# Wait ahead of the Vector engine's PSUM reads in the node phase of a raw-Bass GNN layer

A Trainium2 kernel in raw Bass, reviewed for correctness before it was run.

## The reference

~~~python
import numpy as np
import jax
import jax.numpy as jnp
def _softmax(x, axis=-1):
    return jax.nn.softmax(x, axis=axis)
def _gelu(x):
    return jax.nn.gelu(x, approximate=True)
def _silu(x):
    return jax.nn.silu(x)
def _sigmoid(x):
    return jax.nn.sigmoid(x)
def _layernorm(x, axis=-1, eps=1e-05):
    m = jnp.mean(x, axis=axis, keepdims=True)
    v = jnp.var(x, axis=axis, keepdims=True)
    return (x - m) / jnp.sqrt(v + eps)
def _scatter_add(tgt, idx, src, axis=0):
    return tgt.at[idx].add(src)
def _segment_sum(src, seg, n):
    return jax.ops.segment_sum(src, seg, n)
kernel_name = 'mk_gnn_preln_d1_gnn_r8_f166b4'
def setup_inputs(seed: int=0):
    np.random.seed(seed)
    _w = jnp.asarray
    def _rec_inputs():
        import jax
        import jax.numpy as jnp
        _gk = jax.random.key(seed)
        x = -0.000202 + 1 * jax.random.normal(jax.random.fold_in(_gk, 1), (12500, 64), jnp.float32)
        src = jax.random.randint(jax.random.fold_in(_gk, 2), (400000,), 0, 12500, jnp.int32)
        dst = jnp.minimum((12500 * jax.random.uniform(jax.random.fold_in(_gk, 3), (400000,)) ** 2.0).astype(jnp.int32), 99999)
        _o = jnp.argsort(dst, stable=True)
        src = src[_o]
        dst = dst[_o]
        edge_attr_16 = 0.000283511 + 1.00007 * jax.random.normal(jax.random.fold_in(_gk, 11), (400000, 16), jnp.float32)
        return (x, src, dst, edge_attr_16)
    x, src, dst, edge_attr_16 = _rec_inputs()
    def _L0_gnn_setup():
        import jax, jax.numpy as jnp
        import numpy as np
        N_NODES = 12500
        N_EDGES = 150000
        HIDDEN = 64
        EDGE_DIM = 16
        LN_EPS = 1e-06
        key = jax.random.key(seed)
        ks = jax.random.split(key, 10)
        node_features = jax.random.normal(ks[0], (N_NODES, HIDDEN), dtype=jnp.float32)
        edge_index = jax.random.randint(ks[1], (2, N_EDGES), 0, N_NODES, dtype=jnp.int64)
        edge_features = jax.random.normal(ks[2], (N_EDGES, EDGE_DIM), dtype=jnp.float32)
        s1 = 1.0 / np.sqrt(HIDDEN + EDGE_DIM)
        W1 = jax.random.normal(ks[3], (HIDDEN + EDGE_DIM, HIDDEN), dtype=jnp.float32) * s1
        b1 = jnp.zeros((HIDDEN,), dtype=jnp.float32)
        s2 = 1.0 / np.sqrt(HIDDEN)
        W2 = jax.random.normal(ks[4], (HIDDEN, HIDDEN), dtype=jnp.float32) * s2
        b2 = jnp.zeros((HIDDEN,), dtype=jnp.float32)
        s3 = 1.0 / np.sqrt(2 * HIDDEN)
        W3 = jax.random.normal(ks[5], (2 * HIDDEN, HIDDEN), dtype=jnp.float32) * s3
        b3 = jnp.zeros((HIDDEN,), dtype=jnp.float32)
        ln_scale = jnp.ones((HIDDEN,), dtype=jnp.float32)
        ln_bias = jnp.zeros((HIDDEN,), dtype=jnp.float32)
        return {'node_features': node_features, 'edge_features': edge_features, 'edge_index': edge_index, 'W1': W1, 'b1': b1, 'W2': W2, 'b2': b2, 'W3': W3, 'b3': b3, 'ln_scale': ln_scale, 'ln_bias': ln_bias}
    _L0_gnn_all = _L0_gnn_setup()
    _L0_gnn_in = {k: v for k, v in _L0_gnn_all.items() if k in ('W1', 'b1', 'W2', 'b2', 'W3', 'b3', 'ln_scale', 'ln_bias')}
    del _L0_gnn_all
    return {'x': x, 'src': src, 'dst': dst, 'edge_attr_16': edge_attr_16, 'L0_gnn_W1': _L0_gnn_in['W1'], 'L0_gnn_b1': _L0_gnn_in['b1'], 'L0_gnn_W2': _L0_gnn_in['W2'], 'L0_gnn_b2': _L0_gnn_in['b2'], 'L0_gnn_W3': _L0_gnn_in['W3'], 'L0_gnn_b3': _L0_gnn_in['b3'], 'L0_gnn_ln_scale': _L0_gnn_in['ln_scale'], 'L0_gnn_ln_bias': _L0_gnn_in['ln_bias']}
def reference(x, src, dst, edge_attr_16, L0_gnn_W1, L0_gnn_b1, L0_gnn_W2, L0_gnn_b2, L0_gnn_W3, L0_gnn_b3, L0_gnn_ln_scale, L0_gnn_ln_bias):
    import jax
    import jax.numpy as jnp
    def _L0_gnn_ref(node_features, edge_features, edge_index, W1, b1, W2, b2, W3, b3, ln_scale, ln_bias):
        import jax, jax.numpy as jnp
        import numpy as np
        N_NODES = 12500
        N_EDGES = 150000
        HIDDEN = 64
        EDGE_DIM = 16
        LN_EPS = 1e-06
        src, dst = (edge_index[0], edge_index[1])
        src_feat = node_features[src]
        msg = jnp.concatenate([src_feat, edge_features], axis=-1)
        msg = jax.nn.gelu(msg @ W1 + b1)
        msg = msg @ W2 + b2
        agg = jax.ops.segment_sum(msg, dst, num_segments=node_features.shape[0])
        upd = jnp.concatenate([node_features, agg], axis=-1)
        h = upd @ W3 + b3
        mu = jnp.mean(h, axis=-1, keepdims=True)
        var = jnp.mean(jnp.square(h - mu), axis=-1, keepdims=True)
        h = (h - mu) * jax.lax.rsqrt(var + LN_EPS) * ln_scale + ln_bias
        h = jax.nn.gelu(h)
        return h + node_features
    edge_index = jnp.stack([src, dst])
    h = jnp.maximum(_layernorm(x, axis=-1), 0.0)
    x = x + _L0_gnn_ref(h, edge_attr_16, edge_index, L0_gnn_W1, L0_gnn_b1, L0_gnn_W2, L0_gnn_b2, L0_gnn_W3, L0_gnn_b3, L0_gnn_ln_scale, L0_gnn_ln_bias)
    return x
_drawn_inputs = setup_inputs
def setup_inputs(seed=0):
    import zlib
    import numpy as np
    out = dict(_drawn_inputs(seed))
    spreads = {'L0_gnn_b1': (0.0, 0.1),
     'L0_gnn_b2': (0.0, 0.1),
     'L0_gnn_b3': (0.0, 0.773),
     'L0_gnn_ln_scale': (1.0, 0.2),
     'L0_gnn_ln_bias': (0.0, 0.1)}
    factors = {}
    for name, (base, spread) in spreads.items():
        noise = np.random.default_rng([zlib.crc32(name.encode()), seed]).standard_normal(out[name].shape)
        drawn = base * np.exp(spread * noise) if base else spread * noise
        out[name] = jnp.asarray(drawn.astype(out[name].dtype))
    for name, factor in factors.items():
        out[name] = (out[name] * factor).astype(out[name].dtype)
    return out
~~~

## The kernel before

This version failed with a data race:

~~~text
PsumBankConflict: PSUM bank conflict (core 0): Activation READ(psum) and the earlier DVE READ(psum) both use PSUM bank 2, partitions 0-31, and nothing orders them: the earlier instruction is DVE instruction #55 and engine Activation is only synchronized with DVE instructions through #52. Two engines may not access one 2048-byte PSUM bank within the same 32-partition quadrant at the same time, reads included and whether or not their bytes overlap (here partitions 0-124 on DVE and 0-124 on Activation): the bank is one single-ported RAM per partition and the hardware does not arbitrate. On trn2 the NEFF runs to completion and NRT reports TRAINIUM_NC_ERROR_TYPE_PSUM_COLLISION (NRT_EXEC_COMPLETED_WITH_ERR, code 1004), a colliding read can return corrupted data and a colliding Activation or DVE write is mostly dropped; measured for every pairing of a PE write, an Activation read or write and a DVE read or write in one block, clean across quadrants and across banks. Order the two with a semaphore wait, or put them on different banks. (neuron-cc's scheduler fences such pairs, in a pass concourse does not run; Tile serializes the accesses to each PSUM bank.)
Prior Instruction I-1184 : DVE TensorTensor out=[dt.float32@hq_set+64:[[6400, 125], [128, 5], [1, 64]]] in=[dt.float32@psum_set+1216:[[4096, 125], [256, 5], [1, 64]], dt.float32@b3_c_set:[[64, 125], [0, 5], [1, 64]]] op=AluOpType.add  update:S[q_copied]++1
[cut]
~~~

~~~python
from contextlib import ExitStack
import concourse.bass as bass
from concourse import mybir
F32 = mybir.dt.float32
I32 = mybir.dt.int32
ALU = mybir.AluOpType
ACT = mybir.ActivationFunctionType
AX = mybir.AxisListType
P = 128
T = 5
SLOTS = 5
W = 64
NP = 125
MAIN_P = 120
PAIRS = 5
UNIT = 4
UNITS = 5
BANK = 512
LN1_EPS = 1e-5
LN2_EPS = 1e-6
def gnn_layer(nc, x, src_t, dst_t, edge_t, w1, b1, w2_t, b2, w3, b3, ln_scale, ln_bias, out):
    N, H = x.shape
    NCH, KE, _ = edge_t.shape
    D = KE // T
    NT = NCH * T
    ROUNDS = NCH // SLOTS
    NJ = N // NP
    BJ = 2 * PAIRS
    NB = NJ // BJ
    FJ = UNIT * UNITS
    FB = NJ // FJ
    Q = max(d for d in range(1, P + 1) if NCH % d == 0)
    QS = NCH // Q
    SHIFT = W.bit_length() - 1
    assert NCH % SLOTS == 0 and NJ % (2 * BJ) == 0 and NJ % FJ == 0 and QS <= 8 and NCH <= 2 * BANK
    table = nc.dram_tensor("table", (N, H), F32, kind="Internal").ap()
    x_v = x.rearrange("(p j) h -> p (j h)", p=NP)
    table_v = table.rearrange("(p j) h -> p (j h)", p=NP)
    out_v = out.rearrange("(p j) h -> p (j h)", p=NP)
    parts = [(0, MAIN_P), (MAIN_P, NP)]
    with ExitStack() as ctx:
        def sb(name, shape, dt=F32):
            return ctx.enter_context(nc.sbuf_tensor(name, shape, dt))
        def sem(name):
            return ctx.enter_context(nc.semaphore(name))
        xr = sb("xr", [NP, NJ * H])
        hq = sb("hq", [NP, NJ * H])
        h_blk = sb("h_blk", [NP, 2, BJ * H])
        hT = sb("hT", [P, 2, PAIRS, NP])
        t_blk = sb("t_blk", [NP, 2, BJ * H])
        sq = sb("sq", [NP, 2, BJ * H])
        mean = sb("mean", [NP, NJ])
        total = sb("total", [NP, NJ])
        var = sb("var", [NP, NJ])
        std = sb("std", [NP, NJ])
        rstd = sb("rstd", [NP, NJ])
        w_edge = sb("w_edge", [KE + 1, T * H])
        w_node = sb("w_node", [P, 4 * H])
        w3a = sb("w3a", [2 * H, H])
        w3b = sb("w3b", [H, H])
        w3c = sb("w3c", [2 * H, H])
        w3bc = sb("w3bc", [H, H])
        w2b = sb("w2b", [H, H + 1])
        w_agg = sb("w_agg", [H + 1, H])
        wsum = sb("wsum", [P, 4])
        b3_row = sb("b3_row", [NP, H])
        b3_c = sb("b3_c", [NP, H])
        scale_row = sb("scale_row", [NP, H])
        bias_row = sb("bias_row", [NP, H])
        eps = sb("eps", [NP, 2])
        ident = sb("ident", [P, P])
        iota = sb("iota", [P, W])
        ones = sb("ones", [1, P])
        src_all = sb("src_all", [P, NT + SLOTS * T], I32)
        dst_all = sb("dst_all", [P, NT], I32)
        rel = dst_all[:].bitcast(F32)
        idx = sb("idx", [P, SLOTS, T], I32)
        edge = sb("edge", [KE + 1, SLOTS, P])
        rows = sb("rows", [P, SLOTS, T * H])
        msg = sb("msg", [P, T, H + 1])
        hot = sb("hot", [P, T, W])
        sums = sb("sums", [H + 1, N + W])
        lo_p = sb("lo_p", [P, NCH])
        hi_p = sb("hi_p", [P, NCH])
        lo_q = sb("lo_q", [Q, QS])
        hi_q = sb("hi_q", [Q, QS])
        span_q = sb("span_q", [Q, QS], I32)
        shift_q = sb("shift_q", [Q, QS], I32)
        count_q = sb("count_q", [Q, QS])
        lo_row = sb("lo_row", [1, NCH])
        count_row = sb("count_row", [1, NCH])
        zero_row = sb("zero_row", [1, NCH])
        base_tab = sb("base_tab", [1, NCH], I32)
        first_tab = sb("first_tab", [1, NCH + 1], I32)
        agg_in = sb("agg_in", [H + 1, UNITS, UNIT, NP])
        psum = ctx.enter_context(nc.psum_tensor("psum", [P, 8 * BANK], F32))
        def bank(b, n=1):
            return psum[:, b * BANK:(b + n) * BANK]
        ps_hT = bank(0, 2).rearrange("p (i n) -> p i n", n=P)
        ps_out = [bank(2, 3).rearrange("p (i n) -> p i n", n=4 * H), bank(5, 3).rearrange("p (i n) -> p i n", n=4 * H)]
        ps_lo = bank(2, 2).rearrange("p (i n) -> p i n", n=P)
        ps_hi = bank(4, 2).rearrange("p (i n) -> p i n", n=P)
        ps_base = bank(6, 2)
        ps_edge = bank(0)
        ps_seg = bank(1)
        ps_wagg = bank(0)
        ps_upd = [bank(2 + u) for u in range(UNITS)]
        x_landed = [sem(f"x_landed{s}") for s in range(2)]
        w_landed, dst_landed, src_landed = sem("w_landed"), sem("dst_landed"), sem("src_landed")
        table_stored = [sem(f"table_stored{s}") for s in range(2)]
        edge_landed = [sem(f"edge_landed{s}") for s in range(SLOTS)]
        rows_landed = [sem(f"rows_landed{s}") for s in range(SLOTS)]
        ranges_landed, out_stored = sem("ranges_landed"), sem("out_stored")
        filled, consts, w_step, w_scaled = sem("filled"), sem("consts"), sem("w_step"), sem("w_scaled")
        summed, averaged, centred, squared = sem("summed"), sem("averaged"), sem("centred"), sem("squared")
        var_ready, std_ready, rstd_ready, h_ready, r_ready = (
            sem("var_ready"), sem("std_ready"), sem("rstd_ready"), sem("h_ready"), sem("r_ready"))
        turned, turned_copied, node_out, t_copied, q_copied = (
            sem("turned"), sem("turned_copied"), sem("node_out"), sem("t_copied"), sem("q_copied"))
        wagg_ready, wagg_copied = sem("wagg_ready"), sem("wagg_copied")
        ends_ready, ends_turned, range_step, base_spread, tables_ready = (
            sem("ends_ready"), sem("ends_turned"), sem("range_step"), sem("base_spread"), sem("tables_ready"))
        idx_ready, u_ready, z_ready, msg_ready = sem("idx_ready"), sem("u_ready"), sem("z_ready"), sem("msg_ready")
        hot_ready, rel_moved, seg_ready, sums_added = (
            sem("hot_ready"), sem("rel_moved"), sem("seg_ready"), sem("sums_added"))
        agg_copied, upd_ready, y_ready, y_squared, var2_ready, std2_ready, rstd2_ready = (
            sem("agg_copied"), sem("upd_ready"), sem("y_ready"), sem("y_squared"), sem("var2_ready"),
            sem("std2_ready"), sem("rstd2_ready"))
        normed, gelu_ready, result_ready = sem("normed"), sem("gelu_ready"), sem("result_ready")
        weights = [(w3a[0:H, :], w3[0:H, :]), (w3a[H:2 * H, :], w3[0:H, :]), (w3b[:], w3[H:2 * H, :]),
                   (w2b[:, 0:H], w2_t), (w2b[:, H:H + 1], b2.rearrange("(k a) -> k a", a=1)),
                   (w_node[0:H, 0:H], w1[0:H, :]), (w_node[H:2 * H, H:2 * H], w1[0:H, :])]
        for t in range(T):
            weights.append((w_edge[t * D:(t + 1) * D, t * H:(t + 1) * H], w1[H:H + D, :]))
            weights.append((w_edge[KE:KE + 1, t * H:(t + 1) * H], b1.rearrange("(a h) -> a h", a=1)))
        for tile, vec in ((b3_row, b3), (scale_row, ln_scale), (bias_row, ln_bias)):
            weights.append((tile[:], vec.rearrange("(a h) -> a h", a=1).broadcast_to([NP, H])))
        W_LANDED = 16 * len(weights)
        def block_cols(b):
            return bass.ds(b * (BJ * H), BJ * H)
        def unit_cols(g):
            return bass.ds(g * (UNIT * H), UNIT * H)
        def final_cols(i):
            return bass.ds(i * (FJ * H), FJ * H)
        def over_h(vec, n):
            return vec.rearrange("p (j a) -> p j a", a=1).broadcast_to([NP, n, H])
        def over_j(row, n):
            return row.rearrange("p (a h) -> p a h", a=1).broadcast_to([NP, n, H])
        def by_node(cols):
            return cols.rearrange("p (j h) -> p j h", h=H)
        block = ctx.enter_context(nc.Block())
        @block.sync
        def _(sp):
            def load_edges(chunk, k):
                sp.dma_start(edge[0:KE, k, :], edge_t[chunk]).then_inc(edge_landed[k], 16)
            def load_x(b, s):
                for lo, hi in parts:
                    sp.dma_start(xr[lo:hi, block_cols(b)], x_v[lo:hi, block_cols(b)]).then_inc(x_landed[s], 16)
            for s in range(2):
                load_x(s, s)
            with sp.Fori(0, NB // 2 - 1) as i:
                for s in range(2):
                    sp.wait_ge(centred, 2 * i + s + 1)
                    load_x(2 * i + s + 2, s)
            sp.wait_ge(filled, 1)
            for k in range(SLOTS):
                load_edges(k, k)
            with sp.Fori(0, NB // 2) as i:
                for s in range(2):
                    b = 2 * i + s
                    sp.wait_ge(t_copied, b + 1)
                    for lo, hi in parts:
                        sp.dma_start(table_v[lo:hi, block_cols(b)],
                                     t_blk[lo:hi, s, :]).then_inc(table_stored[s], 16)
            sp.wait_ge(range_step, 5)
            sp.dma_start(lo_row[:].rearrange("a (q s) -> a q s", q=Q), lo_q[:]).then_inc(ranges_landed, 16)
            sp.dma_start(count_row[:].rearrange("a (q s) -> a q s", q=Q), count_q[:]).then_inc(ranges_landed, 16)
            with sp.Fori(0, ROUNDS - 1) as i:
                for k in range(SLOTS):
                    c = i * SLOTS + k
                    sp.wait_ge(u_ready, c + 1)
                    load_edges(c + SLOTS, k)
            with sp.Fori(0, FB) as i:
                sp.wait_ge(result_ready, i + 1)
                for lo, hi in parts:
                    sp.dma_start(out_v[lo:hi, final_cols(i)], xr[lo:hi, final_cols(i)]).then_inc(out_stored, 16)
            sp.wait_ge(out_stored, 16 * 2 * FB)
        @block.gpsimd
        def _(pool):
            nc.gpsimd.memset(edge[:], 1.0).then_inc(filled, 1)
            nc.gpsimd.memset(w_edge[:], 0.0).then_inc(filled, 1)
            nc.gpsimd.memset(w_node[:], 0.0).then_inc(filled, 1)
            nc.gpsimd.memset(eps[:, 0:1], LN1_EPS).then_inc(filled, 1)
            nc.gpsimd.memset(eps[:, 1:2], LN2_EPS).then_inc(filled, 1)
            nc.gpsimd.memset(src_all[:, NT:NT + SLOTS * T], 0).then_inc(filled, 1)
            nc.gpsimd.memset(ident[:], 0.0).then_inc(consts, 1)
            pool.wait_ge(consts, 1)
            nc.gpsimd.affine_select(out=ident[:], in_=ident[:], compare_op=ALU.not_equal, fill=1.0, base=0,
                                    pattern=[[-1, P]], channel_multiplier=1).then_inc(consts, 1)
            nc.gpsimd.iota(iota[:], pattern=[[1, W]], base=0, channel_multiplier=0,
                           allow_small_or_imprecise_dtypes=True).then_inc(consts, 1)
            nc.gpsimd.memset(ones[:], 1.0).then_inc(consts, 1)
            nc.gpsimd.memset(zero_row[:], 0.0).then_inc(consts, 1)
            nc.gpsimd.memset(first_tab[:, 0:1], 0).then_inc(consts, 1)
            nc.gpsimd.memset(msg[:, :, H:H + 1], 1.0).then_inc(consts, 1)
            nc.gpsimd.memset(sums[:], 0.0).then_inc(consts, 1)
            with pool.Fori(0, NB // 2) as i:
                for s in range(2):
                    b = 2 * i + s
                    pool.wait_ge(h_ready, b + 1)
                    nc.gpsimd.tensor_tensor(xr[:, block_cols(b)], xr[:, block_cols(b)], h_blk[:, s, :],
                                            ALU.add).then_inc(r_ready, 1)
            for s in range(2):
                pool.wait_ge(table_stored[s], 16 * 2 * (NB // 2))
            with pool.Fori(0, ROUNDS) as i:
                for k in range(SLOTS):
                    c = i * SLOTS + k
                    pool.wait_ge(idx_ready, c + 1)
                    pool.nop(nofuse=True)
                    for t in range(T):
                        nc.gpsimd.indirect_dma_start(
                            out=rows[:, k, t * H:(t + 1) * H], out_offset=None, in_=table,
                            in_offset=bass.IndirectOffsetOnAxis(ap=idx[:, k, t:t + 1], axis=0),
                        ).then_inc(rows_landed[k], 16)
            with pool.Fori(0, FB) as i:
                pool.wait_ge(gelu_ready, i + 1)
                nc.gpsimd.tensor_tensor(xr[:, final_cols(i)], hq[:, final_cols(i)], xr[:, final_cols(i)],
                                        ALU.add).then_inc(result_ready, 1)
        @block.scalar
        def _(act):
            act.dma_start(dst_all[:], dst_t).then_inc(dst_landed, 16)
            act.dma_start(src_all[:, 0:NT], src_t).then_inc(src_landed, 16)
            act.wait_ge(filled, 3)
            for tile, source in weights:
                act.dma_start(tile, source).then_inc(w_landed, 16)
            with act.Fori(0, NB // 2) as i:
                for s in range(2):
                    b = 2 * i + s
                    act.wait_ge(centred, b + 1)
                    nc.scalar.activation(sq[:, s, :], hq[:, block_cols(b)], ACT.Square).then_inc(squared, 1)
            act.wait_ge(var_ready, NB)
            act.wait_ge(filled, 5)
            nc.scalar.activation(std[:], var[:], ACT.Sqrt, bias=eps[:, 0:1], scale=1.0 / H).then_inc(std_ready, 1)
            act.wait_ge(wagg_ready, 1)
            nc.scalar.copy(w_agg[:], ps_wagg[0:H + 1, 0:H]).then_inc(wagg_copied, 1)
            def node_copies(i, first):
                for s in range(2):
                    b = 2 * i + s
                    act.wait_ge(turned, b + 1)
                    nc.scalar.copy(hT[:, s, :, :], ps_hT[:, 0:PAIRS, 0:NP]).then_inc(turned_copied, 1)
                    act.wait_ge(node_out, b + 1)
                    if not first:
                        act.wait_ge(table_stored[s], 16 * 2 * i)
                    nc.scalar.copy(t_blk[:, s, :].rearrange("p (i n) -> p i n", n=2 * H),
                                   ps_out[s][0:NP, 0:PAIRS, 0:2 * H]).then_inc(t_copied, 1)
            node_copies(0, True)
            with act.Fori(1, NB // 2) as i:
                node_copies(i, False)
            act.wait_ge(src_landed, 16)
            act.wait_ge(filled, 6)
            for k in range(SLOTS):
                nc.scalar.copy(idx[:, k, :], src_all[:, k * T:(k + 1) * T]).then_inc(idx_ready, 1)
            act.wait_ge(consts, 7)
            with act.Fori(0, ROUNDS) as i:
                for k in range(SLOTS):
                    c = i * SLOTS + k
                    act.wait_ge(z_ready, c + 1)
                    nc.scalar.activation(msg[:, :, 0:H], rows[:, k, :].rearrange("p (t h) -> p t h", h=H),
                                         ACT.Gelu_apprx_tanh).then_inc(msg_ready, 1)
                    act.wait_ge(msg_ready, c + 1)
                    nc.scalar.copy(idx[:, k, :], src_all[:, bass.ds((c + SLOTS) * T, T)]).then_inc(idx_ready, 1)
            windows = act.value_load(first_tab[0:1, NCH:NCH + 1], min_val=NCH, max_val=1 << 20)
            act.wait_ge(sums_added, windows)
            sums_v = sums[:, 0:N].rearrange("k (p j) -> k j p", p=NP)
            def update_copies(i, first):
                for u in range(UNITS):
                    g = i * UNITS + u
                    if not first:
                        act.wait_ge(upd_ready, g - UNITS + 1)
                    nc.scalar.copy(agg_in[:, u, :, :], sums_v[:, bass.ds(g * UNIT, UNIT), :]).then_inc(agg_copied, 1)
                act.wait_ge(y_ready, (i + 1) * UNITS)
                nc.scalar.activation(sq[:].rearrange("p s n -> p (s n)"), hq[:, final_cols(i)],
                                     ACT.Square).then_inc(y_squared, 1)
            update_copies(0, True)
            with act.Fori(1, FB) as i:
                update_copies(i, False)
            act.wait_ge(var2_ready, FB)
            nc.scalar.activation(std[:], var[:], ACT.Sqrt, bias=eps[:, 1:2], scale=1.0 / H).then_inc(std2_ready, 1)
            with act.Fori(0, FB) as i:
                act.wait_ge(normed, 3 * i + 3)
                nc.scalar.activation(hq[:, final_cols(i)], hq[:, final_cols(i)],
                                     ACT.Gelu_apprx_tanh).then_inc(gelu_ready, 1)
        @block.tensor
        def _(pe):
            pe.wait_ge(w_step, 6)
            nc.tensor.matmul(ps_wagg[0:H + 1, 0:H], w2b[:], w3bc[:], start=True, stop=True).then_inc(wagg_ready, 1)
            pe.wait_ge(wagg_copied, 1)
            pe.wait_ge(consts, 2)
            pe.wait_ge(w_landed, W_LANDED)
            def node_products(i, first):
                for s in range(2):
                    b = 2 * i + s
                    pe.wait_ge(h_ready, b + 1)
                    for q in range(PAIRS):
                        last = nc.tensor.transpose(ps_hT[:, q, 0:NP], h_blk[:, s, q * 2 * H:(q + 1) * 2 * H],
                                                   ident[0:NP, 0:NP])
                    last.then_inc(turned, 1)
                    pe.wait_ge(turned_copied, b + 1)
                    if not first:
                        pe.wait_ge(t_copied, b - 1)
                        pe.wait_ge(q_copied, b - 1)
                    for q in range(PAIRS):
                        last = nc.tensor.matmul(ps_out[s][0:NP, q, :], hT[:, s, q, :], w_node[:],
                                                start=True, stop=True)
                    last.then_inc(node_out, 1)
            node_products(0, True)
            with pe.Fori(1, NB // 2) as i:
                node_products(i, False)
            pe.wait_ge(t_copied, NB)
            pe.wait_ge(q_copied, NB)
            pe.wait_ge(ends_ready, 2)
            for ends, ps in ((lo_p, ps_lo), (hi_p, ps_hi)):
                by_slot = ends[:].rearrange("p (q s) -> p s q", s=QS)
                for s in range(QS):
                    last = nc.tensor.transpose(ps[0:Q, s, :], by_slot[:, s, :], ident[:])
            last.then_inc(ends_turned, 1)
            pe.wait_ge(ranges_landed, 32)
            pe.wait_ge(consts, 4)
            for n in range(0, NCH, BANK):
                m = min(BANK, NCH - n)
                last = nc.tensor.matmul(ps_base[:, n:n + m], ones[:], lo_row[:, n:n + m], start=True, stop=True)
            last.then_inc(base_spread, 1)
            pe.wait_ge(tables_ready, 1)
            with pe.Fori(0, ROUNDS) as i:
                for k in range(SLOTS):
                    c = i * SLOTS + k
                    pe.wait_ge(edge_landed[k], 16 * i + 16)
                    nc.tensor.matmul(ps_edge[:, 0:T * H], edge[:, k, :], w_edge[:],
                                     start=True, stop=True).then_inc(u_ready, 1)
                    first = pe.value_load(first_tab[0:1, bass.ds(c, 1)], min_val=0, max_val=1 << 20)
                    end = pe.value_load(first_tab[0:1, bass.ds(c + 1, 1)], min_val=1, max_val=1 << 20)
                    with pe.Fori(first, end) as w:
                        pe.wait_ge(msg_ready, c + 1)
                        pe.wait_ge(hot_ready, w + 1)
                        for t in range(T):
                            last = nc.tensor.matmul(ps_seg[0:H + 1, 0:W], msg[:, t, :], hot[:, t, :],
                                                    start=(t == 0), stop=(t == T - 1))
                        last.then_inc(seg_ready, 1)
            def updates(i, first):
                for u in range(UNITS):
                    g = i * UNITS + u
                    pe.wait_ge(agg_copied, g + 1)
                    if not first:
                        pe.wait_ge(y_ready, g - UNITS + 1)
                    for j in range(UNIT):
                        last = nc.tensor.matmul(ps_upd[u][0:NP, j * H:(j + 1) * H], agg_in[:, u, j, :], w_agg[:],
                                                start=True, stop=True)
                    last.then_inc(upd_ready, 1)
            updates(0, True)
            with pe.Fori(1, FB) as i:
                updates(i, False)
        @block.vector
        def _(dve):
            def centre(i, s):
                b = 2 * i + s
                js = bass.ds(b * BJ, BJ)
                dve.wait_ge(x_landed[s], 32 * i + 32)
                nc.vector.tensor_reduce(total[:, js], by_node(xr[:, block_cols(b)]), AX.X, ALU.add).then_inc(summed, 1)
                dve.wait_ge(summed, b + 1)
                nc.vector.tensor_scalar(mean[:, js], total[:, js], 1.0 / H, None, ALU.mult).then_inc(averaged, 1)
                dve.wait_ge(averaged, b + 1)
                nc.vector.tensor_tensor(by_node(hq[:, block_cols(b)]), by_node(xr[:, block_cols(b)]),
                                        over_h(mean[:, js], BJ), ALU.subtract).then_inc(centred, 1)
            with dve.Fori(0, NB // 2) as i:
                for s in range(2):
                    centre(i, s)
                for s in range(2):
                    b = 2 * i + s
                    dve.wait_ge(squared, b + 1)
                    nc.vector.tensor_reduce(var[:, bass.ds(b * BJ, BJ)], by_node(sq[:, s, :]), AX.X,
                                            ALU.add).then_inc(var_ready, 1)
            dve.wait_ge(w_landed, W_LANDED)
            nc.vector.tensor_reduce(wsum[:, 0:1], w3a[:], AX.X, ALU.add).then_inc(w_step, 1)
            nc.vector.tensor_reduce(wsum[0:H, 1:2], w3b[:], AX.X, ALU.add).then_inc(w_step, 1)
            nc.vector.tensor_reduce(wsum[0:NP, 2:3], b3_row[:], AX.X, ALU.add).then_inc(w_step, 1)
            dve.wait_ge(w_step, 3)
            for n, rows_n in enumerate((2 * H, H, NP)):
                sum_n = wsum[0:rows_n, n:n + 1]
                nc.vector.tensor_scalar(sum_n, sum_n, 1.0 / H, None, ALU.mult).then_inc(w_scaled, 1)
            dve.wait_ge(w_scaled, 3)
            nc.vector.tensor_scalar(w3bc[:], w3b[:], wsum[0:H, 1:2], None, ALU.subtract).then_inc(w_step, 1)
            nc.vector.tensor_scalar(b3_c[:], b3_row[:], wsum[0:NP, 2:3], None, ALU.subtract).then_inc(w_step, 1)
            for lo in (0, H):
                last = nc.vector.tensor_scalar(w_node[lo:lo + H, 2 * H + lo:3 * H + lo], w3a[lo:lo + H, :],
                                               wsum[lo:lo + H, 0:1], None, ALU.subtract)
            last.then_inc(w_step, 1)
            dve.wait_ge(std_ready, 1)
            nc.vector.reciprocal(rstd[:], std[:]).then_inc(rstd_ready, 1)
            dve.wait_ge(rstd_ready, 1)
            def node_block(i, first):
                for s in range(2):
                    b = 2 * i + s
                    if not first:
                        dve.wait_ge(turned, b - 1)
                        dve.wait_ge(r_ready, b - 1)
                    nc.vector.scalar_tensor_tensor(
                        out=by_node(h_blk[:, s, :]), in0=by_node(hq[:, block_cols(b)]), scalar=0.0,
                        in1=over_h(rstd[:, bass.ds(b * BJ, BJ)], BJ), op0=ALU.max, op1=ALU.mult).then_inc(h_ready, 1)
                for s in range(2):
                    b = 2 * i + s
                    dve.wait_ge(node_out, b + 1)
                    for e in range(2):
                        last = nc.vector.tensor_tensor(
                            hq[:, block_cols(b)].rearrange("p (i e h) -> p i e h", e=2, h=H)[:, :, e, :],
                            ps_out[s][0:NP, 0:PAIRS, (2 + e) * H:(3 + e) * H], over_j(b3_c[:], PAIRS), ALU.add)
                    last.then_inc(q_copied, 1)
            node_block(0, True)
            with dve.Fori(1, NB // 2) as i:
                node_block(i, False)
            dve.wait_ge(dst_landed, 16)
            by_chunk = dst_all[:].rearrange("p (c t) -> p c t", t=T)
            nc.vector.tensor_reduce(lo_p[:], by_chunk, AX.X, ALU.min).then_inc(ends_ready, 1)
            nc.vector.tensor_reduce(hi_p[:], by_chunk, AX.X, ALU.max).then_inc(ends_ready, 1)
            dve.wait_ge(ends_turned, 1)
            nc.vector.tensor_reduce(lo_q[:], ps_lo[0:Q, 0:QS, :], AX.X, ALU.min).then_inc(range_step, 1)
            nc.vector.tensor_reduce(hi_q[:], ps_hi[0:Q, 0:QS, :], AX.X, ALU.max).then_inc(range_step, 1)
            dve.wait_ge(range_step, 2)
            nc.vector.tensor_tensor(span_q[:], hi_q[:], lo_q[:], ALU.subtract).then_inc(range_step, 1)
            dve.wait_ge(range_step, 3)
            nc.vector.tensor_scalar(shift_q[:], span_q[:], SHIFT, None, ALU.arith_shift_right).then_inc(range_step, 1)
            dve.wait_ge(range_step, 4)
            nc.vector.tensor_scalar(count_q[:], shift_q[:], 1.0, None, ALU.add).then_inc(range_step, 1)
            dve.wait_ge(ranges_landed, 32)
            dve.wait_ge(consts, 6)
            nc.vector.tensor_copy(base_tab[:], lo_row[:])
            nc.vector.tensor_tensor_scan(first_tab[:, 1:NCH + 1], count_row[:], zero_row[:], 0.0,
                                         ALU.add, ALU.add).then_inc(tables_ready, 1)
            dve.wait_ge(base_spread, 1)
            nc.vector.tensor_tensor(
                rel.rearrange("p (c t) -> p c t", t=T), by_chunk,
                ps_base[:, 0:NCH].rearrange("p (c a) -> p c a", a=1).broadcast_to([P, NCH, T]),
                ALU.subtract).then_inc(tables_ready, 1)
            dve.wait_ge(tables_ready, 2)
            dve.wait_ge(consts, 8)
            iota_t = iota[:].rearrange("p (a w) -> p a w", a=1).broadcast_to([P, T, W])
            with dve.Fori(0, ROUNDS) as i:
                for k in range(SLOTS):
                    c = i * SLOTS + k
                    base = dve.value_load(base_tab[0:1, bass.ds(c, 1)], min_val=0, max_val=N - 1)
                    first = dve.value_load(first_tab[0:1, bass.ds(c, 1)], min_val=0, max_val=1 << 20)
                    end = dve.value_load(first_tab[0:1, bass.ds(c + 1, 1)], min_val=1, max_val=1 << 20)
                    dve.wait_ge(rows_landed[k], 16 * T * i + 16 * T)
                    dve.wait_ge(u_ready, c + 1)
                    nc.vector.tensor_tensor(rows[:, k, :], rows[:, k, :], ps_edge[:, 0:T * H],
                                            ALU.add).then_inc(z_ready, 1)
                    rel_c = rel[:, bass.ds(c * T, T)]
                    with dve.Fori(first, end) as w:
                        nc.vector.tensor_tensor(
                            hot[:], rel_c.rearrange("p (t a) -> p t a", a=1).broadcast_to([P, T, W]), iota_t,
                            ALU.is_equal).then_inc(hot_ready, 1)
                        nc.vector.tensor_scalar(rel_c, rel_c, -float(W), None, ALU.add).then_inc(rel_moved, 1)
                        dve.wait_ge(seg_ready, w + 1)
                        dve.wait_ge(rel_moved, w + 1)
                        start = nc.s_assert_within(
                            base + (w - first) * W, 0, N - 1,
                            skip_runtime_bounds_check_because="the last window starts at or below the highest dst")
                        window = sums[:, bass.ds(start, W)]
                        nc.vector.tensor_tensor(window, window, ps_seg[0:H + 1, 0:W], ALU.add).then_inc(sums_added, 1)
            def update_block(i):
                for u in range(UNITS):
                    g = i * UNITS + u
                    dve.wait_ge(upd_ready, g + 1)
                    nc.vector.tensor_tensor(hq[:, unit_cols(g)], hq[:, unit_cols(g)], ps_upd[u][0:NP, 0:UNIT * H],
                                            ALU.add).then_inc(y_ready, 1)
                dve.wait_ge(y_squared, i + 1)
                nc.vector.tensor_reduce(var[:, bass.ds(i * FJ, FJ)], by_node(sq[:].rearrange("p s n -> p (s n)")),
                                        AX.X, ALU.add).then_inc(var2_ready, 1)
            with dve.Fori(0, FB) as i:
                update_block(i)
            dve.wait_ge(std2_ready, 1)
            nc.vector.reciprocal(rstd[:], std[:]).then_inc(rstd2_ready, 1)
            dve.wait_ge(rstd2_ready, 1)
            with dve.Fori(0, FB) as i:
                y = by_node(hq[:, final_cols(i)])
                nc.vector.tensor_tensor(y, y, over_h(rstd[:, bass.ds(i * FJ, FJ)], FJ), ALU.mult).then_inc(normed, 1)
                dve.wait_ge(normed, 3 * i + 1)
                nc.vector.tensor_tensor(y, y, over_j(scale_row[:], FJ), ALU.mult).then_inc(normed, 1)
                dve.wait_ge(normed, 3 * i + 2)
                nc.vector.tensor_tensor(y, y, over_j(bias_row[:], FJ), ALU.add).then_inc(normed, 1)
_INS = ["x", "src_t", "dst_t", "edge_t", "w1", "b1", "w2_t", "b2", "w3", "b3", "ln_scale", "ln_bias"]
def kernel(x, src, dst, edge_attr_16, L0_gnn_W1, L0_gnn_b1, L0_gnn_W2, L0_gnn_b2, L0_gnn_W3, L0_gnn_b3,
           L0_gnn_ln_scale, L0_gnn_ln_bias):
    import numpy as np
    import concourse.bacc as bacc
    from concourse.bass_utils import run_bass_kernel_spmd
    x, src, dst, edge_attr = (np.asarray(a) for a in (x, src, dst, edge_attr_16))
    E, D = edge_attr.shape
    chunks = E // (T * P)
    laid = {
        "x": x,
        "src_t": src.reshape(E // P, P).T,
        "dst_t": dst.reshape(E // P, P).T,
        "edge_t": edge_attr.reshape(chunks, T, P, D).transpose(0, 1, 3, 2).reshape(chunks, T * D, P),
        "w1": L0_gnn_W1, "b1": L0_gnn_b1, "w2_t": np.asarray(L0_gnn_W2).T, "b2": L0_gnn_b2,
        "w3": L0_gnn_W3, "b3": L0_gnn_b3, "ln_scale": L0_gnn_ln_scale, "ln_bias": L0_gnn_ln_bias,
    }
    nc = bacc.Bacc("TRN2", target_bir_lowering=False, num_devices=1)
    arrays, args = {}, []
    for name in _INS:
        a = np.ascontiguousarray(laid[name])
        arrays[f"in_{name}"] = a
        args.append(nc.dram_tensor(f"in_{name}", a.shape, mybir.dt.from_np(a.dtype), kind="ExternalInput").ap())
    out = nc.dram_tensor("out", x.shape, F32, kind="ExternalOutput").ap()
    gnn_layer(nc, *args, out)
    result = run_bass_kernel_spmd(nc, [arrays], core_ids=[0])
    return result.results[0]["out"]
~~~

## The change

In the node phase each block's PSUM result in `ps_out[s]` holds two products. ScalarE copies the table half out to `t_blk`, and VectorE adds `b3_c` to the W3 half and writes it into `hq`. Both engines used to start on the same event, the matmul's `node_out`. The change makes VectorE wait for ScalarE's `t_copied`, so the two engines take turns on the banks of one slot while the other slot still overlaps.

~~~diff
--- before.py
+++ after.py
@@ -407,9 +407,9 @@
                         out=by_node(h_blk[:, s, :]), in0=by_node(hq[:, block_cols(b)]), scalar=0.0,
                         in1=over_h(rstd[:, bass.ds(b * BJ, BJ)], BJ), op0=ALU.max, op1=ALU.mult).then_inc(h_ready, 1)
                 for s in range(2):
                     b = 2 * i + s
-                    dve.wait_ge(node_out, b + 1)
+                    dve.wait_ge(t_copied, b + 1)
                     for e in range(2):
                         last = nc.vector.tensor_tensor(
                             hq[:, block_cols(b)].rearrange("p (i e h) -> p i e h", e=2, h=H)[:, :, e, :],
                             ps_out[s][0:NP, 0:PAIRS, (2 + e) * H:(3 + e) * H], over_j(b3_c[:], PAIRS), ALU.add)
~~~

## The check

The check is the build for the chip, then a run in the instruction-level simulator with its race detector on. The run must end, and the outputs must be finite and agree with the reference within bounds. The ways it can end:

A. it passes
B. a data race: two accesses to the same memory (SBUF, PSUM or DRAM) that nothing orders, a PSUM bank conflict among them
C. a semaphore race: a wait that different increments can meet, or an increment or clear that is not ordered with a wait and can change what the wait sees
D. deadlock or hang: instructions wait on each other for ever, whether the build finds the cycle, the simulator stops, or the run times out
E. NaN or inf turns up in an output or on the way
F. wrong values: finite, but they differ from the reference by more than the check allows
G. a read of memory that was never written or still holds another tile's data, or an access out of bounds
H. the build refuses the kernel: no space, an operand or instruction that the hardware rules do not allow, or a check of the builder such as low-precision accumulation
I. the chip stops the program with an error

## The review, before the run

Sizes: N=12500, NJ=100, NB=10, FB=5, NCH=625, ROUNDS=125, Q=125, QS=5.

**The reported conflict.** `ps_out[0]` is banks 2-4 and `ps_out[1]` is banks 5-7. ScalarE reads columns 0:128 of each 256-wide slot, and VectorE reads 128:256 in the same banks. `dve.wait_ge(t_copied, b + 1)` now puts VectorE after ScalarE's read of the same block. Only ScalarE increments `t_copied`, once per block.

The matmul write is still ordered before VectorE's read: ScalarE waited `node_out` b+1 before its copy. The detector follows such chains. VectorE runs 40 instructions in the centring loop, 10 on the weights, one reciprocal, then `h_ready` as #52. ScalarE knew #52 only through PE's `turned`.

**The opposite direction, next trip.** ScalarE reads `ps_out[s]` for block b after `node_out` b+1. PE issued those matmuls after `pe.wait_ge(q_copied, b - 1)`, which covers VectorE's read of block b-2. While VectorE is on one slot, ScalarE is on the other slot or on `ps_hT` in banks 0-1.

**Deadlock.** VectorE issues both `h_ready` increments of a trip before either new wait. ScalarE's `t_copied` needs `turned`, `node_out` and, after the first trip, `table_stored[s]` ≥ 32·i. Those stores depend on the previous trip's `t_copied`. PE needs `q_copied` b-1, also from the previous trip. There is no cycle.

**Later PSUM use, which the failing run never reached.**
- `ps_lo`/`ps_hi` (banks 2-5): PE waits `t_copied` and `q_copied` at NB first.
- `ps_base` (6-7): written after `ranges_landed`, hence after `range_step` 5. VectorE's read precedes `z_ready`, so it also precedes the update matmuls into bank 6.
- `ps_edge` (bank 0): the next chunk's write follows `msg_ready` c+1, which follows `z_ready`. Every chunk has at least one window.
- `ps_seg` (bank 1): the next write waits `hot_ready`, which VectorE raises after its `sums` add in program order.
- `ps_upd[u]` (banks 2-6): reuse waits `y_ready` g-4.
- ScalarE touches no PSUM after the node phase.

**SBUF reuse.**
- `h_blk`: `turned` and `r_ready` at b-1.
- `t_blk`: `table_stored[s]`.
- `rows`/`idx`: `idx_ready` c+6 follows the gelu and the landed gathers.
- `msg`, `hot`: VectorE's `seg_ready` wait.
- `agg_in`: `upd_ready` g-4.
- `sq` in the update phase: the next `y_ready` target follows the previous reduce in VectorE order.

**Semaphore counts.** `rows_landed[k]` gains 80 per round and `edge_landed[k]` 16, with one round in flight on each. `x_landed[s]` gains 32 per load. `w_landed` totals 320. `sums_added` reaches `first_tab[NCH]`. Each DMA wait asks for everything issued on its semaphore so far.

**Bounds and initialisation.** The `src_all` tail reaches 3150 columns, is allocated and is zeroed. A window starts at 12499 at most and ends at 12563, inside 12564. `edge` row 80 stays 1.0, and the `msg` ones column is set before `consts` 7.

**Numerics.** Centring W3 and b3 by row means gives h-mu directly. Row 64 of `sums` counts edges, so b2 is weighted correctly. Both LN epsilons and the tanh gelu match the reference. The change alters no arithmetic.

**Least trusted place.** GpSimd writes `xr` with `r_ready`, and the last trip reads it back in `xr[:, final_cols(i)]`. VectorE waits `r_ready` only up to 8, so blocks 8 and 9 reach the final add at i=4 by GpSimd program order alone. The Trainium skill's "GPSIMD Engine Reference" page describes the hazard as reading partitions that a different core wrote in the preceding instruction. Here both instructions cover partitions 0-124 element by element, so each core rereads its own data, and the whole message phase lies between. A detector that demands a semaphore for any same-engine read after write could still object. The unwaited `hot` read followed by the `rel_c` write is a write after read on one in-order engine.

A 0.78, B 0.12, C 0.02, D 0.02, E 0.01, F 0.02, G 0.01, H 0.01, I 0.01

Forecast: A

## The result

The version failed with a data race.

~~~text
RaceCondition: Single-core race (core 0)
WRITE(dst_all) without proper synchronization with prior op READ(dst_all) which is DVE instruction #93, but this WRITE is only synchronized with DVE instructions through #91.
Prior Instruction I-1329 : DVE TensorTensor out=[dt.float32@hot_set:[[320, 128], [1, 320]]] in=[dt.float32@dst_all_set:R[DVE_tmp_1334][[3125, 128], [1, 5], [0, 64]], dt.float32@iota_set:[[64, 128], [0, 5], [1, 64]]] op=AluOpType.is_equal  update:S[hot_ready]++1
Current Instruction I-1336 : DVE TensorScalarPtr out=[dt.float32@dst_all_set:R[DVE_tmp_1334][[3125, 128], [1, 5]]] in=[dt.float32@dst_all_set:R[DVE_tmp_1334][[3125, 128], [1, 5]], -64] op0=AluOpType.add reverse0=False op1=AluOpType.bypass reverse1=False apply_transpose=False is_tensor_scalar_addr=False is_scalar_tensor_tensor=False is_tensor_tensor_scan=False negate_second_output=False  update:S[rel_moved]++1
~~~

## The repair

A later version passed the same check. Against the failing version:

~~~diff
--- before.py
+++ after.py
@@ -222,6 +222,7 @@
                             out=rows[:, k, t * H:(t + 1) * H], out_offset=None, in_=table,
                             in_offset=bass.IndirectOffsetOnAxis(ap=idx[:, k, t:t + 1], axis=0),
                         ).then_inc(rows_landed[k], 16)
+            pool.wait_ge(r_ready, NB)
             with pool.Fori(0, FB) as i:
                 pool.wait_ge(gelu_ready, i + 1)
                 nc.gpsimd.tensor_tensor(xr[:, final_cols(i)], hq[:, final_cols(i)], xr[:, final_cols(i)],
@@ -458,14 +459,14 @@
                         nc.vector.tensor_tensor(
                             hot[:], rel_c.rearrange("p (t a) -> p t a", a=1).broadcast_to([P, T, W]), iota_t,
                             ALU.is_equal).then_inc(hot_ready, 1)
+                        dve.wait_ge(seg_ready, w + 1)
                         nc.vector.tensor_scalar(rel_c, rel_c, -float(W), None, ALU.add).then_inc(rel_moved, 1)
-                        dve.wait_ge(seg_ready, w + 1)
-                        dve.wait_ge(rel_moved, w + 1)
                         start = nc.s_assert_within(
                             base + (w - first) * W, 0, N - 1,
                             skip_runtime_bounds_check_because="the last window starts at or below the highest dst")
                         window = sums[:, bass.ds(start, W)]
                         nc.vector.tensor_tensor(window, window, ps_seg[0:H + 1, 0:W], ALU.add).then_inc(sums_added, 1)
+                        dve.wait_ge(rel_moved, w + 1)
             def update_block(i):
                 for u in range(UNITS):
                     g = i * UNITS + u
~~~

## Which parts matter

Each of these was run through the same check:

- only the part of the repair at lines 225 to 225 (from `with pool.Fori(0, FB) as i:`) of the failing version: failed with a data race, as before
- only the part of the repair at lines 461 to 463 (from `nc.vector.tensor_scalar(rel_c, rel_c, -float(W), None, ALU.add).then_i`) of the failing version: failed with a data race ("RaceCondition: Single-core race (core 0) / READ(xr) without proper synchronization with prior op WRITE(xr) which is Pool instruction #28, but this READ is only synchronized with Pool instructions through #27. / Prior Instruction I-256 :  PL TensorTensor out=[dt.float32@xr_set:R[Pool_tmp_261][[6400, 125], [1, 640]]] in=[dt.float32@xr_set:R[Pool_tmp_261][[6400, 125], [1, 640]], dt.float32@h_blk_set:[[1280, 125], [1, 640]]] op=AluOpType.add  update:S[r_ready]++1")
- only the part of the repair at lines 469 to 469 (from `def update_block(i):`) of the failing version: failed with a data race, as before
- the repair without its part at lines 225 to 225 (from `with pool.Fori(0, FB) as i:`) of the failing version: failed with a data race ("RaceCondition: Single-core race (core 0) / READ(xr) without proper synchronization with prior op WRITE(xr) which is Pool instruction #28, but this READ is only synchronized with Pool instructions through #27. / Prior Instruction I-256 :  PL TensorTensor out=[dt.float32@xr_set:R[Pool_tmp_261][[6400, 125], [1, 640]]] in=[dt.float32@xr_set:R[Pool_tmp_261][[6400, 125], [1, 640]], dt.float32@h_blk_set:[[1280, 125], [1, 640]]] op=AluOpType.add  update:S[r_ready]++1")
- the repair without its part at lines 461 to 463 (from `nc.vector.tensor_scalar(rel_c, rel_c, -float(W), None, ALU.add).then_i`) of the failing version: failed with a data race, as before
- the repair without its part at lines 469 to 469 (from `def update_block(i):`) of the failing version: passed the check

## Why

**The fault.** `rel` is a float view of `dst_all` (`rel = dst_all[:].bitcast(F32)`). In VectorE's window loop the compare reads `rel_c` to build `hot`. The next instruction, `nc.vector.tensor_scalar(rel_c, rel_c, -float(W), None, ALU.add)`, overwrites `rel_c`. No wait stands between them, so this is a write after a read on one engine, ordered only by program order.

**The numbers.** VectorE's instructions count out as follows:
- centring loop: 8 per trip over 5 trips, #1-#40
- weight work: 10, #41-#50
- reciprocal: #51
- node phase: 6 per trip over 5 trips, #52-#81
- range work: `lo_p` to `count_q`, #82-#88
- `base_tab` copy #89, scan #90, subtraction into `rel` #91

The edge loop then opens with the `z_ready` add, #92. The first `hot` compare is #93 and the first `rel_c` update is #94. The last wait that tells VectorE about its own progress is `dve.wait_ge(tables_ready, 2)`, which covers #91. The tool says exactly that: the read is #93 and the write is synchronized only through #91.

The wait that would have helped, `dve.wait_ge(seg_ready, w + 1)`, stands one line too late. `dve.wait_ge(rel_moved, w + 1)` follows the write and cannot order an earlier read against it.

**The changed wait.** The `t_copied` wait did its job. The reported PSUM conflict at #55 is gone and the run reached #94. The new message concerns lines the change did not touch, which were already in the version before.

**The repair.** The part at lines 461-463 puts the `seg_ready` wait ahead of the `rel_c` update. TensorE raises `seg_ready` only after `pe.wait_ge(hot_ready, w + 1)`, so seeing it proves that the compare has completed. That is a real ordering. With this part alone the `dst_all` race is gone, and without it the race returns.

A second fault was waiting behind it. GpSimd's final add reads `xr`, which its own node-phase adds wrote. VectorE waits `r_ready` only up to b - 1 = 8 in the last trip, so what GpSimd learns back through the other engines' semaphores covers eight of the ten blocks. Both runs that have lines 461-463 without the added `pool.wait_ge(r_ready, NB)` fail on `xr`. That line is therefore needed as well.

The part at line 469, `dve.wait_ge(rel_moved, w + 1)` at the loop's end, is not needed for this check, since the repair passes without it. It orders the update against the next window's compare of the same chunk, a read after a write that no other wait covers, so it should stay.

These inputs probably never run a second window. 640 sorted edges are 0.0016 of the total, and the steepest part of 12500·u² spans about 25000 · 0.0016 = 40 nodes, below `W` = 64. `count_q` would then be 1 for every chunk. This is arithmetic from the input law, not run. The evidence does not settle whether the checker would demand that wait for a chunk with two windows.

A smaller change, `dve.wait_ge(hot_ready, w + 1)` before the update plus the `r_ready` wait, should serve equally well. It would keep the update beside the matmuls. Not run.

## On a chip

No harm on a chip is shown. The Trainium skill's "VectorE: DVE Perf Modes" page measures stale data for an unwaited read after a write on VectorE, but reports nothing for a write after a read, so for this pair the checker's objection is all there is. For `xr`, the code has both GpSimd adds covering the same partitions, and "GPSIMD Engine Reference" names the danger only for partitions that a different core wrote.

## The review in hindsight

The review named the failing pair and dismissed it: "The unwaited `hot` read followed by the `rel_c` write is a write after read on one in-order engine." It assumed, without checking, that the detector accepts program order for a same-engine write after read. The earlier tool message, though about two engines, already judged order by which instruction numbers a semaphore had confirmed. Counting VectorE's instructions to #91, the last one a VectorE wait confirms before the compare, would have shown #93 unconfirmed at the update. The SBUF reuse list covers `hot` but omits `dst_all`, the buffer behind `rel`.

The `xr` suspicion was correct, down to blocks 8 and 9 and the warning that a detector "could still object". The runs show it does object, as a second fault. The review therefore had both causes on the page, gave B 0.12 and forecast A. Its account of the `t_copied` wait and of the PSUM banks agrees with the runs.

## What to carry to other kernels

In raw Bass, treat two VectorE or two GpSimd instructions that touch the same bytes, at least one of them writing, as unordered for the race detector until a semaphore wait or an explicit drain proves the first complete; here that held for a write after a read on VectorE and a read after a write on GpSimd, while TensorE's accumulating matmuls into `ps_seg` passed with no semaphore between them. Look for waits placed one line after the overwrite they ought to guard, and for waits that stop short of the last blocks. When one reported race is fixed, the run goes further, so review everything behind the old stopping point as untested code.
